# A change to a kernel

A Trainium2 kernel in raw Bass. Each change is traced through the code before it is run; then its result is given, and at the end why.

## The inputs

From the reference program:

~~~python
kernel_name = 'mk_perceiver_d2_seqx_r2_3d34b5'
~~~

The reference program's inputs, by name, type and shape:

~~~text
x: float32 [8, 64, 512]
ctx_1024: float32 [8, 1601, 512]
L0_xattn_q_w: float32 [512, 512]
L0_xattn_q_b: float32 [512]
L0_xattn_k_w: float32 [512, 512]
L0_xattn_k_b: float32 [512]
L0_xattn_v_w: float32 [512, 512]
L0_xattn_v_b: float32 [512]
L0_xattn_o_w: float32 [512, 512]
L0_xattn_o_b: float32 [512]
L0_attn_Wq: float32 [512, 1024]
L0_attn_Wk: float32 [512, 1024]
L0_attn_Wv: float32 [512, 1024]
L0_attn_Wo: float32 [1024, 512]
L0_attn_bo: float32 [512]
L0_ffn_w_gate: float32 [1408, 512]
L0_ffn_w_up: float32 [1408, 512]
L0_ffn_w_down: float32 [512, 1408]
L1_xattn_Wq: float32 [512, 512]
L1_xattn_bq: float32 [512]
L1_xattn_Wk: float32 [512, 512]
L1_xattn_bk: float32 [512]
L1_xattn_Wv: float32 [512, 512]
L1_xattn_bv: float32 [512]
L1_xattn_Wo: float32 [512, 512]
L1_xattn_bo: float32 [512]
L1_xattn_rel_k_table: float32 [65, 32]
L1_xattn_rel_v_table: float32 [65, 32]
L1_attn_ln1_g: float32 [512]
L1_attn_ln1_b: float32 [512]
L1_attn_ln2_g: float32 [512]
L1_attn_ln2_b: float32 [512]
L1_attn_time_decay: float32 [512]
L1_attn_time_first: float32 [512]
L1_attn_time_mix_k: float32 [512]
L1_attn_time_mix_v: float32 [512]
L1_attn_time_mix_r: float32 [512]
L1_attn_att_Wk: float32 [512, 512]
L1_attn_att_Wv: float32 [512, 512]
L1_attn_att_Wr: float32 [512, 512]
L1_attn_att_Wo: float32 [512, 512]
L1_attn_cm_k: float32 [512]
L1_attn_cm_r: float32 [512]
L1_attn_ffn_Wk: float32 [2048, 512]
L1_attn_ffn_Wr: float32 [512, 512]
L1_attn_ffn_Wv: float32 [512, 2048]
L1_ffn_Win: float32 [512, 64]
L1_ffn_bin_: float32 [64]
L1_ffn_W1: float32 [64, 16]
L1_ffn_b1: float32 [64, 16]
L1_ffn_W2: float32 [64, 16]
L1_ffn_b2: float32 [64]
L1_ffn_Wout: float32 [64, 512]
L1_ffn_bout: float32 [512]
~~~

## The kernel

This version passes the check below. Parts that the changes do not touch are left out, as marked.

~~~python
from contextlib import ExitStack
import numpy as np
import concourse.bass as bass
from concourse import mybir
from concourse.alu_op_type import AluOpType as ALU
ACT = mybir.ActivationFunctionType
AX = mybir.AxisListType
F32 = mybir.dt.float32
F32R = mybir.dt.float32r
U32 = mybir.dt.uint32
P = 128
B, SQ, D = 8, 64, 512
SK = 1601
TOK = B * SQ
NT = TOK // P
# ... lines 16 to 39 left out
    def tensor(self, name, shape, dt=F32):
        t = self.nc.alloc_sbuf_tensor_at(name, shape, dt, offset=self.at)
        self.placed[name] = (self.at, shape)
        self.at += -(-4 * int(np.prod(shape[1:])) // 32) * 32
        return t
# ... lines 45 to 47 left out
def over(ap, axis, n):
# ... lines 49 to 51 left out
    return wide.broadcast_to(shape)
class Norm:
# ... lines 54 to 72 left out
    def pool(self, pool, t):
# ... lines 74 to 77 left out
        nc.gpsimd.tensor_tensor(self.rstd[:, t:t + 1], self.rstd[:, t:t + 1], self.half[:, t:t + 1], ALU.pow).then_inc(self.rstd_ready, 1)
    def tensor(self, pe, t, bank, src, ident):
        pe.wait_ge(self.tile_ready, t + 1)
        for c in range(KC):
            last = self.nc.tensor.transpose(bank[:, c * P:(c + 1) * P], src[:, t, c * P:(c + 1) * P], ident)
        last.then_inc(self.transposed, 1)
    def scalar(self, act, t, bank, xt):
        act.wait_ge(self.transposed, t + 1)
        self.nc.scalar.copy(xt[:, :, t * P:(t + 1) * P], bank.rearrange("p (c n) -> p c n", c=KC)).then_inc(self.xt_ready, 1)
def linear_to_tokens(nc, bank, xt, t, w, n0, n1, chunks=KC):
# ... lines 88 to 91 left out
def linear_to_features(nc, bank, w, g, xt, chunks=KC):
# ... lines 93 to 95 left out
def local_projections(nc, sem, s):
    with ExitStack() as ctx:
# ... lines 98 to 101 left out
        kvx = sb("kvx", [P, KC, TOK])
# ... lines 103 to 110 left out
        bank = s.bank
# ... lines 112 to 165 left out
        def _(act):
            for t in range(NT):
                nm.scalar(act, t, bank(t), s.XT)
            for t in range(NT):
                act.wait_ge(kt_ps, t + 1)
                nc.scalar.copy(s.KT[:, 0:KC, t * P:(t + 1) * P],
                               bank(t).rearrange("p (g n) -> p g n", g=KC)).then_inc(kq_in, 1)
            act.wait_ge(bq_zero, 1)
            for t in range(NT):
                act.wait_ge(qt_ps, t + 1)
                for h in range(4):
                    rows = slice(32 * h, 32 * h + 32)
                    for b in range(2):
                        nc.scalar.copy(s.BQ[rows, h // 2:HP:2, 2 * t + b, (h % 2) * SQ:(h % 2 + 1) * SQ],
# ... lines 180 to 211 left out
def small_attention(nc, sem, s, name, dh, scale, mask, w_out, out_bias, prefetch, at, nm, pt_at=None, beside=None):
    with ExitStack() as ctx:
# ... lines 214 to 221 left out
        oT = sb("oT", [P, groups, TOK])
# ... lines 223 to 225 left out
        pt_ps, pt_out, o_ps, o_out, y_ps, x_done = (sem(name + n) for n in ("pt_ps", "pt_out", "o_ps", "o_out", "y_ps", "x_done"))
        xb_ready, dv = sem(name + "xb_ready"), sem(name + "dve_step")
        bank = s.bank
# ... lines 229 to 234 left out
        def _(pe):
# ... lines 236 to 264 left out
            def project(t):
                pe.wait_ge(o_out, t + 1)
                if t >= 2:
                    pe.wait_ge(x_done, t - 1)
                linear_to_tokens(nc, bank(6 + t % 2), oT, t, s.w[w_out], 0, D, groups).then_inc(y_ps, 1)
# ... lines 270 to 280 left out
        def _(dve):
            ch = Chain(dve, dv)
            def residual(t):
                dve.wait_ge(xb_ready, NT)
                dve.wait_ge(y_ps, t + 1)
                nc.vector.tensor_tensor(s.X[:, t, :], bank(6 + t % 2), s.X[:, t, :], ALU.add).then_inc(x_done, 1)
                dve.wait_ge(x_done, t + 1)
                nm.moments(ch, t, s.X)
            def soften(t):
# ... lines 290 to 293 left out
                if mask:
                    m = s.mask[:].unsqueeze(1).unsqueeze(1).broadcast_to([P, 2, HP, SQ])
# ... lines 296 to 299 left out
                last = nc.vector.tensor_tensor(sc[:, t % 2], both, mx[:, t % 2].unsqueeze(3).broadcast_to([P, 2, HP, SQ]),
                                               ALU.subtract)
                last.then_inc(shifted, 1)
            def weigh(t):
# ... lines 304 to 308 left out
                nc.vector.tensor_tensor(pr[:, t % 2].rearrange("p h b k -> p b h k"), sc[:, t % 2],
                                        sm[:, t % 2].unsqueeze(3).broadcast_to([P, 2, HP, SQ]),
# ... lines 311 to 331 left out
        def _(act):
# ... lines 333 to 336 left out
            for t in range(NT):
# ... lines 338 to 344 left out
                nc.scalar.copy(pT[:, t % 2].rearrange("p h n -> p (h n)"),
                               s.PS[:, 2:4, :].rearrange("p b n -> p (b n)")).then_inc(pt_out, 1)
                act.wait_ge(o_ps, t + 1)
                nc.scalar.copy(oT[:, :, t * P:(t + 1) * P].rearrange("p g (b q) -> p b g q", b=2),
# ... lines 349 to 361 left out
def split_product(nc, bank, parts, chunks=KC):
# ... lines 363 to 369 left out
def self_projections(nc, sem, s, nm):
    with ExitStack() as ctx:
        bq_zero = sem("bq1_zero")
        names = "k_ps k_out q_ps q_out v_ps v_out xt_hi xt_lo k_hi k_lo q_hi q_lo v_hi v_lo"
        S = {n: sem("b3_" + n) for n in names.split()}
        bank = s.bank
# ... lines 376 to 378 left out
        xt_hi = Region(nc, s.bias_at).tensor("xt1_hi", [P, KC, TOK], F32R)
# ... lines 380 to 413 left out
        def _(act):
            def rounded(n, g):
                nc.scalar.copy(hi[n][:, :, group(g)], whole[n][:, :, group(g)]).then_inc(S[n + "_hi"], 1)
# ... lines 417 to 419 left out
            for t in range(NT):
                nm.scalar(act, t, bank(t), s.XT)
                nc.scalar.copy(xt_hi[:, :, group(t)], bank(t).rearrange("p (c n) -> p c n", c=KC)).then_inc(S["xt_hi"], 1)
# ... lines 423 to 430 left out
            for g in range(HP):
                rounded("v", g)
                act.wait_ge(S["q_ps"], g + 1)
                for h in range(2):
                    rows = slice(64 * h, 64 * h + 64)
                    nc.scalar.copy(s.BQ[rows, g, :, h * SQ:(h + 1) * SQ],
# ... lines 437 to 461 left out
class Fp4:
    EXPONENT = 0x7F800000
    MAGIC = 1.5 * 2.0 ** 22
    def __init__(self, nc, sem, region, name, width, stages):
# ... lines 466 to 468 left out
        self.scale, self.inverse = tensors("scale", F32, width // BLOCK), region.tensor(name + "_inverse", [P, width // BLOCK])
        self.divided, self.rounded, self.done = (sem(name + "_" + n) for n in ("divided", "rounded", "done"))
    def divide(self, dve, ch, n, x):
        nb, r, v = x.shape[1], n % self.stages, self.nc.vector
        if n >= self.stages:
            dve.wait_ge(self.done, n - self.stages + 1)
        sc, inv = self.scale[r][:, 0:nb], self.inverse[:, 0:nb]
        q, magic = self.q[r][:, 0:nb * BLOCK], self.magic[r][:, 0:nb * BLOCK]
        ch.link(v.tensor_reduce(sc, x, AX.X, ALU.max, apply_absolute_value=True))
        ch.link(v.tensor_scalar(sc, sc, float(np.float32(1 / 6)), 1e-12, ALU.mult, ALU.max))
        ch.link(v.reciprocal(inv, sc))
        ch.link(v.tensor_scalar(inv, inv, 1.0 - 2.0 ** -23, None, ALU.mult))
        ch.link(v.tensor_tensor(q.rearrange("p (n j) -> p n j", j=BLOCK), x, inv.unsqueeze(2).broadcast_to([P, nb, BLOCK]), ALU.mult))
        ch.link(v.tensor_scalar(magic.bitcast(U32), q.bitcast(U32), self.EXPONENT, None, ALU.bitwise_and))
        v.tensor_scalar(magic, magic, 1.0, self.MAGIC, ALU.max, ALU.mult).then_inc(self.divided, 1)
# ... lines 484 to 489 left out
    def join(self, eng, ops, n, x):
        nb, r = x.shape[1], n % self.stages
        eng.wait_ge(self.rounded, 2 * n + 2)
        ops.tensor_tensor(x, self.q[r][:, 0:nb * BLOCK].rearrange("p (n j) -> p n j", j=BLOCK),
                                     self.scale[r][:, 0:nb].unsqueeze(2).broadcast_to([P, nb, BLOCK]), ALU.mult).then_inc(self.done, 1)
def blocks(ap):
    return ap.rearrange("p (n j) -> p n j", j=BLOCK)
class WeightRounding:
# ... lines 498 to 502 left out
    def __init__(self, nc, sem, region, s):
# ... lines 504 to 508 left out
        self.inverse = region.tensor("fp4w_inverse", [P, 2, nb])
# ... lines 510 to 523 left out
    def vector(self, dve, ch, count):
        v = self.nc.vector
        for n in range(self.started, min(self.started + count, self.CHUNKS), 2):
# ... lines 527 to 534 left out
            sc, inv = self.scale[n // 2 % len(self.scale)][:], self.inverse[:]
# ... lines 536 to 540 left out
            for k in range(2):
                if n + k >= self.STAGES:
                    self.wait_joined(dve, n + k - self.STAGES)
                v.tensor_tensor(blocks(self.q[(n + k) % self.STAGES][:]), self.chunk(n + k),
                                inv[:, k].unsqueeze(2).broadcast_to([P, self.WIDTH // BLOCK, BLOCK]), ALU.mult).then_inc(self.divided, 1)
# ... lines 546 to 566 left out
    def join(self, ops, n):
        return ops.tensor_tensor(self.chunk(n), blocks(self.q[n % self.STAGES][:]),
                                 self.scale_of(n).unsqueeze(2).broadcast_to([P, self.WIDTH // BLOCK, BLOCK]), ALU.mult)
# ... lines 570 to 579 left out
def fp4_layer(nc, sem, s, nm, after):
# ... lines 581 to 594 left out
    hT = raw.tensor("hT", [P, IC, TOK])
    fp4 = Fp4(nc, sem, raw, "fp4", INNER, 3)
    load_wd, dv, turned, turned_out = sem("load_wd"), sem("b5_dve_step"), sem("b5_turned"), sem("b5_turned_out")
    g_ps, u_ps, silu_done, h_done, y_ps, x_done = (sem("b5_" + n) for n in ("g_ps", "u_ps", "silu", "h_done", "y_ps", "x_done"))
    bank = s.bank
# ... lines 600 to 629 left out
    with nc.Block() as block:
# ... lines 631 to 646 left out
        def _(dve):
            ch = Chain(dve, dv)
            def divide(n):
                name, j, x = chunks[n]
                if name == "x":
                    dve.wait_ge(nm.tile_ready, j + 1)
                elif name == "d":
                    dve.wait_ge(load_wd, 16)
                else:
                    dve.wait_ge(h_done, NP * (j + 1))
                fp4.divide(dve, ch, n, x)
# ... lines 658 to 666 left out
            def residual(t):
                dve.wait_ge(y_ps, t + 1)
                nc.vector.tensor_tensor(s.X[:, t, :], s.X[:, t, :], bank(6 + t % 2), ALU.add).then_inc(x_done, 1)
                dve.wait_ge(x_done, t + 1)
                after.moments(ch, t, s.X)
            divide(X0), divide(X0 + 1), divide(X0 + 2), join(X0), divide(X0 + 3), join(X0 + 1), divide(D0), join(X0 + 2)
            divide(D0 + 1), join(X0 + 3), product(0), divide(D0 + 2), join(D0), product(1), divide(D0 + 3), join(D0 + 1)
            product(2), divide(H0), join(D0 + 2), product(3), join(D0 + 3), product(4), join(H0), product(5), divide(H0 + 1)
            product(6), product(7), join(H0 + 1), product(8), divide(H0 + 2), residual(0), product(9), join(H0 + 2)
            product(10, 11), divide(H0 + 3), residual(1), join(H0 + 3)
# ... lines 677 to 682 left out
        def _(act):
            def empty(ks):
                for k in ks:
                    to = groups[k][1]
                    act.wait_ge(turned, k + 1)
                    nc.scalar.copy(to, bank(k % 2)[:, 0:to.shape[1] * P].rearrange("p (c n) -> p c n", n=P)).then_inc(turned_out, 1)
# ... lines 689 to 699 left out
        def _(pe):
# ... lines 701 to 708 left out
            for kind, k in ORDER:
# ... lines 710 to 720 left out
                else:
                    pe.wait_ge(turned_out, ends[H0 + k])
                    if k >= 2:
                        pe.wait_ge(x_done, k - 1)
                    linear_to_tokens(nc, bank(6 + k % 2), hT, k, wdT, 0, D, IC).then_inc(y_ps, 1)
# ... lines 726 to 738 left out
PAIRS = 4 * OCT
# ... lines 740 to 743 left out
VISITS = [(b, c) for b in range(B) for c in range(NCH)]
# ... lines 745 to 758 left out
UNITS = [[u for c in range(NCH) for u in units_of_visit(b * NCH + c)] for b in range(B - 1)]
LAST = (B - 1) * NCH
# ... lines 761 to 776 left out
def period(p):
# ... lines 778 to 781 left out
    if p == B:
# ... lines 783 to 787 left out
    else:
        order = "trps"
        pairs = LAST_PAIR_SLOTS if p == B - 1 else PAIR_SLOTS
        turns = lambda j: (13, 14, 15, 16)[j] if j < 4 else pairs[j // 4 - 1] + j % 4
        weighs = lambda kt: pairs[kt // 2]
        scored, spread = ((21, 25, 29, 33, 39, 41, 47, 49), 45) if p == B - 1 else ((23, 28, 33, 38, 43, 48, 54, 56), 52)
# ... lines 794 to 810 left out
PERIODS = [(p, p - 1, period(p)) for p in range(B + 1)]
def cross_attention(nc, sem, s, nm, after, after2):
    rel_scr = nc.dram_tensor("rel_scr", [B, PAIRS, P, SKEW], F32, kind="Internal").ap()
    p_scr = nc.dram_tensor("p_scr", [PAIRS, P, SKEW], F32, kind="Internal").ap()
    bank = s.bank
# ... lines 816 to 827 left out
    qT = m.tensor("qT", [P, KC, TOK])
    s.YT = m.tensor("YT", [P, KC, TOK])
    vbias = m.tensor("vbias", [P, D])
    spread = m.tensor("spread", [P, OCT * P])
    inverse, inverse_rows = m.tensor("inverse", [P, PAIRS]), m.tensor("inverse_rows", [PAIRS, P])
# ... lines 833 to 848 left out
    names = ("l_small zeroed p_zeroed one_set q_ps q_out v_hi v_lo k_hi k_lo dve_step bias_ready relk_ready "
             "split_hi split_lo k_ps v_ps k_out_act k_out_dve v_out rel_ps rel_out_act rel_out_dve "
             "s_ps corrected s_out peaked exped t_ps et_out pv_done r_ps r_out inverted normed e_stored near_loaded "
             "biased y_ps added").split()
    S = {n: sem("x_" + n) for n in names}
# ... lines 854 to 907 left out
    with nc.Block() as block:
        @block.sync
        def _(sp):
# ... lines 911 to 922 left out
            for b in range(B):
# ... lines 924 to 929 left out
            for p, ba, items in PERIODS:
                if p == B:
                    sp.wait_ge(S["s_ps"], len(S_JOBS) * B)
                    sp.dma_start(s.w3o[:], s.dram["w3o"]).then_inc(s.loaded["w3o"], 16)
                    sp.dma_start(s.b3o[:], s.dram["b3o"].partition_broadcast(P)).then_inc(s.loaded["b3o"], 16)
                for c in range(NCH):
# ... lines 936 to 940 left out
                    if c == 3 and p + 1 < B:
# ... lines 942 to 947 left out
        def _(pool):
# ... lines 949 to 951 left out
            for q in range(len(VISITS)):
# ... lines 953 to 956 left out
                nc.gpsimd.tensor_tensor(ctx_hi[r][:, :, 0:n], ctx_raw[r][:, :, 0:n],
                                        one[:].unsqueeze(1).broadcast_to([P, KC, n]), ALU.mult).then_inc(S["split_hi"], 1)
# ... lines 959 to 968 left out
        def _(pe):
# ... lines 970 to 1017 left out
            def scores(b, job):
# ... lines 1019 to 1023 left out
                if b == 0 and job == 0:
                    pe.wait_ge(S["rel_out_act"], 2 * B)
                    pe.wait_ge(S["rel_out_dve"], 2 * B)
# ... lines 1027 to 1034 left out
            def turn(b, j):
                last_batch = b == B - 1
                dst = bank((BANK_T, 0, 1)[j % 3] if last_batch else BANK_T)
                if j == 0:
                    pe.wait_ge(S["r_out"], 2 * b)
                    if last_batch:
                        pe.wait_ge(S["s_out"], 4 * B * len(S_JOBS))
# ... lines 1042 to 1073 left out
            def spread_inverse(b, step):
                if step == 0:
                    pe.wait_ge(S["et_out"], T_GROUPS * (b + 1))
                    pe.wait_ge(S["inverted"], b + 1)
                    last = nc.tensor.transpose(bank(BANK_T)[0:PAIRS, 0:P], inverse[:], s.ident[:])
# ... lines 1079 to 1084 left out
            def output(t):
                pe.wait_ge(s.loaded["w3o"], 16)
                pe.wait_ge(S["normed"], 2 * t + 2)
                pe.wait_ge(S["s_out"], 4 * B * len(S_JOBS))
                if t >= 2:
                    pe.wait_ge(S["added"], t - 1)
                linear_to_tokens(nc, bank(2 + t % 2), s.YT, t, s.w3o, 0, D).then_inc(S["y_ps"], 1)
            for p, ba, items in PERIODS:
                for kind, k in items:
                    if kind == "u":
                        half_unit(UNITS[p][k // 2], k % 2)
                        if p == 0 and k % 2 and k // 2 < B:
# ... lines 1097 to 1108 left out
        def _(act):
# ... lines 1110 to 1117 left out
            for g in range(KC):
                nc.scalar.copy(wk_hi[:, g], raw_k[:, g]).then_inc(S["k_hi"], 1)
# ... lines 1120 to 1127 left out
            def relative_copy(b):
# ... lines 1129 to 1131 left out
                for r in range(2):
                    nc.scalar.copy(rel_out[b % 2][:, :, r, :],
                                   bank(r)[:, 0:OCT * SKEW].rearrange("p (o k) -> p o k", o=OCT)).then_inc(S["rel_out_act"], 1)
            def turned(b, j):
                kt = j // 2
                n = EDGE if kt == KT_TILES else keys_of_tile(kt)[1]
                src = bank((BANK_T, 0, 1)[j % 3] if b == B - 1 else BANK_T)
# ... lines 1139 to 1141 left out
                nc.scalar.copy(ET[0:n, j % ET_RING, :], src[0:n, :]).then_inc(S["et_out"], 1)
            def exponentials(b):
                act.wait_ge(S["peaked"], b + 1)
                if b >= 1:
                    act.wait_ge(S["inverted"], b)
# ... lines 1147 to 1149 left out
            def inverse_copy(b, step):
                act.wait_ge(S["r_ps"], 2 * b + step + 1)
                if step == 0:
                    nc.scalar.copy(inverse_rows[:], bank(BANK_T)[0:PAIRS, 0:P]).then_inc(S["r_out"], 1)
                else:
                    if b >= 1:
                        act.wait_ge(S["normed"], b)
                    nc.scalar.copy(spread[:], bank(BANK_T)[:, 0:OCT * P]).then_inc(S["r_out"], 1)
            for p, ba, items in PERIODS:
                for kind, k in items:
                    if kind == "u" and k % 2:
# ... lines 1161 to 1163 left out
                        if p == 0 and k // 2 < B:
# ... lines 1165 to 1172 left out
        def _(dve):
# ... lines 1174 to 1184 left out
            ch.add(v.tensor_tensor(relk[:, 0:SKEW - 1], relk[:, 0:SKEW - 1],
                                   relk[:, SKEW - 1:SKEW].broadcast_to([P, SKEW - 1]), ALU.subtract))
# ... lines 1187 to 1216 left out
            def score_copies(b, job):
# ... lines 1218 to 1228 left out
                if b == 0 and job == 0:
                    for r in range(2):
                        dve.wait_ge(rel_stored[r], 16 * (B // 2))
# ... lines 1232 to 1242 left out
            def invert(b):
                dve.wait_ge(S["exped"], PAIRS * (b + 1))
                if b >= 1:
                    dve.wait_ge(S["r_ps"], 2 * b - 1)
                v.reciprocal(inverse[:], total[:]).then_inc(S["inverted"], 1)
# ... lines 1248 to 1252 left out
            def add_output(t):
                dve.wait_ge(S["biased"], t + 1)
                dve.wait_ge(S["y_ps"], t + 1)
# ... lines 1256 to 1264 left out
            for p, ba, items in PERIODS:
                for kind, k in items:
                    if kind == "u" and k % 2:
# ... lines 1268 to 1272 left out
                        if p == 0 and k // 2 < B:
# ... lines 1274 to 1276 left out
                    elif kind == "t" and k == 6:
                        invert(ba)
# ... lines 1279 to 1285 left out
    m = Region(nc, s.after_base)
    s.x0, s.vecs, s.fwr = m.tensor("x0", [P, NT, D]), m.tensor("vecs", [P, len(VECS), KC]), m.tensor("fwr", [P, KC, D])
    s.after_x0 = m.at
    s.aw = {n: m.tensor(n, [P, KC, D]) for n in ("awk", "awv", "awr", "awo")}
    s.after_aw = m.at
    s.w3o, s.b3o = m.tensor("w3o", [P, KC, D]), m.tensor("b3o", [P, D])
    s.late = {"w3o": s.w3o, "b3o": s.b3o, "vecs": s.vecs, "fwr": s.fwr, **s.aw}
    s.late_end = m.at
    s.b8 = Region(nc, nc.sbuf_usable_end // 32 * 32 - 4 * HC * KC * P)
    s.fwk_at = s.b8.at
    s.fwk = s.b8.tensor("fwk", [P, HC, KC, P])
def cross_output(nc, sem, s, nm, nm2):
    last = NT - 1
    dv = sem("b8_dve_step")
    y_ps, x_done = (sem("b8_" + n) for n in ("y_ps", "x_done"))
    out = s.bank(4)
    with nc.Block() as block:
        @block.sync
        def _(sp):
            sp.dma_start(s.fwk[:], s.dram["fwk"]).then_inc(s.loaded["fwk"], 16)
        @block.tensor
        def _(pe):
            linear_to_tokens(nc, out, s.YT, last, s.w3o, 0, D).then_inc(y_ps, 1)
        @block.gpsimd
        def _(pool):
            nm.pool(pool, last)
            nm2.pool(pool, last)
        @block.vector
        def _(dve):
            ch = Chain(dve, dv)
            dve.wait_ge(y_ps, 1)
            nc.vector.tensor_tensor(s.X[:, last, :], s.X[:, last, :], out, ALU.add).then_inc(x_done, 1)
            dve.wait_ge(x_done, 1)
            nm.moments(ch, last, s.X)
            nm.apply(dve, last, s.X, s.x0)
            dve.wait_ge(nm.tile_ready, NT)
            nm2.moments(ch, last, s.x0)
            nm2.apply(dve, last, s.x0, s.XN)
VECS = ("ln1_g", "ln1_b", "mix_k", "mix_v", "mix_r", "first", "decay", "ln2_g", "ln2_b", "cm_k", "cm_r")
PADDED = SQ + 1
PAST = -1e38
RESET = -2e38
class Turned:
    def __init__(self, nc, sem, s, name, vec, gain, bias):
        self.nc, self.s, self.gain, self.bias = nc, s, vec(gain), vec(bias)
        self.turned, self.ready, self.diff = (sem(name + n) for n in ("turned", "ready", "diff"))
    def tensor(self, pe, nm):
        s = self.s
        pe.wait_ge(nm.tile_ready, NT)
        for c in range(KC):
            for t in range(NT):
                last = self.nc.tensor.transpose(s.bank(c)[:, t * P:(t + 1) * P], s.XN[:, t, c * P:(c + 1) * P], s.ident[:])
            last.then_inc(self.turned, 1)
    def scalar(self, act, xa):
        for c in range(KC):
            act.wait_ge(self.turned, c + 1)
            self.nc.scalar.activation(xa[:, c, :, 1:], self.s.bank(c).rearrange("p (b q) -> p b q", b=B), ACT.Identity,
                                      bias=self.bias[:, c:c + 1], scale=self.gain[:, c:c + 1]).then_inc(self.ready, 1)
    def pool(self, pool, xa, diff):
        self.nc.gpsimd.memset(xa[:, :, :, 0:1], 0.0).then_inc(self.diff, 1)
        pool.wait_ge(self.diff, 1)
        for c in range(KC):
            pool.wait_ge(self.ready, c + 1)
            self.nc.gpsimd.tensor_tensor(diff[:, c], xa[:, c, :, 1:], xa[:, c, :, 0:SQ], ALU.subtract).then_inc(self.diff, 1)
    def vector(self, dve, xa, diff, mixes, mixed):
        for mix, out in mixes:
            for c in range(KC):
                dve.wait_ge(self.diff, c + 2)
                self.nc.vector.scalar_tensor_tensor(out[:, c], diff[:, c], mix[:, c:c + 1], xa[:, c, :, 0:SQ],
                                                    ALU.mult, ALU.add).then_inc(mixed, 1)
def time_mix(nc, sem, s, nm, after):
    m = Region(nc, s.after_aw)
    vec = lambda n: s.vecs[:, VECS.index(n), :]
    w = s.aw
    batched = lambda n: m.tensor(n, [P, KC, B, SQ])
    padded = lambda n: m.tensor(n, [P, KC, B, PADDED])
    xa, diff = padded("xa"), batched("diff")
    xk, xv, xr = batched("xk"), batched("xv"), batched("xr")
    kp, vp, gate, top, fade = padded("kp"), padded("vp"), batched("gate"), padded("top"), padded("fade")
    p3, p4 = padded("pow_past"), padded("pow_now")
# ... lines 1366 to 1378 stand in the diff
    with nc.Block() as block:
        @block.tensor
        def _(pe):
            tr.tensor(pe, nm)
            flat = lambda x, c: x[:, c].rearrange("p b q -> p (b q)")
            split = lambda x: x.rearrange("p (b q) -> p b q", b=B)
            pe.wait_ge(s.loaded["awk"], 16)
            pe.wait_ge(tr.ready, KC)
            for c in range(KC):
                pe.wait_ge(S["mixed"], c + 1)
                for o in range(KC):
                    last = nc.tensor.matmul(bank(4 + o), w["awk"][:, c, o * P:(o + 1) * P], flat(xk, c), start=(c == 0), stop=(c == KC - 1))
                    if c == KC - 1:
                        last.then_inc(S["k_ps"], 1)
            pe.wait_ge(s.loaded["awv"], 16)
            pe.wait_ge(S["mixed"], 2 * KC)
            for o in range(KC):
                linear_to_features(nc, bank(o), w["awv"], o, xv[:].rearrange("p c b q -> p c (b q)")).then_inc(S["v_ps"], 1)
            pe.wait_ge(s.loaded["awr"], 16)
            pe.wait_ge(S["mixed"], 3 * KC)
            pe.wait_ge(S["k_in"], KC)
            def receptance(o):
                pe.wait_ge(S["v_in"], o + 1)
                linear_to_features(nc, bank(o), w["awr"], o, xr[:].rearrange("p c b q -> p c (b q)")).then_inc(S["r_ps"], 1)
            def add(out, x, y):
                nc.tensor.matmul(out, s.ident[:], x, start=True, stop=False)
# ... lines 1405 to 1411 stand in the diff
            def add_num(o):
                if o >= 2:
                    pe.wait_ge(S["gated"], o - 1)
                pe.wait_ge(S["num_pool"], 2 * o + 2)
                pe.wait_ge(S["num_part"], o + 1)
                add(split(bank(6 + o % 2)), num[:, o], out_now[:, o, :, 1:]).then_inc(S["num_ps"], 1)
            receptance(0), add_den(0), add_num(0), receptance(1), add_den(1), add_num(1), receptance(2), add_den(2)
            receptance(3), add_num(2), add_den(3), add_num(3)
            pe.wait_ge(S["gate_in"], KC)
            pe.wait_ge(s.loaded["awo"], 16)
            for c in range(KC):
                pe.wait_ge(S["gated"], c + 1)
                for t in range(NT):
                    last = nc.tensor.matmul(bank(t), gate[:, c].rearrange("p b q -> p (b q)")[:, t * P:(t + 1) * P], w["awo"][:, c, :],
                                            start=(c == 0), stop=(c == KC - 1))
                    if c == KC - 1:
                        last.then_inc(S["y_ps"], 1)
        @block.scalar
        def _(act):
            act.wait_ge(s.loaded["vecs"], 16)
            nc.scalar.activation(wpos[:], vec("decay"), ACT.Exp).then_inc(S["decay_exp"], 1)
            tr.scalar(act, xa)
            split = lambda b: b.rearrange("p (b q) -> p b q", b=B)
            for o in range(KC):
                act.wait_ge(S["k_ps"], o + 1)
                nc.scalar.copy(kp[:, o, :, 1:], split(bank(4 + o))).then_inc(S["k_in"], 1)
            act.wait_ge(S["biases"], 1)
            for o in range(KC):
                act.wait_ge(S["top_done"], 2 * o + 2)
                col = lambda x: x[:, o:o + 1]
                powers = ((p3[:, o, :, 1:], 1.0, col(wpos)), (p4[:, o, :, 1:], -1.0, col(wneg)),
                          (p1[:, o], 1.0, col(vec("first"))), (p2[:, o], -1.0, col(nfirst)))
                for x, sign, bias in powers:
                    nc.scalar.activation(x, step_of_k[:, o], ACT.Relu, scale=sign, bias=bias).then_inc(S["rectified"], 1)
                for k, (x, _, _) in enumerate(powers):
                    act.wait_ge(S["rectified"], 4 * o + k + 1)
                    nc.scalar.activation(x, x, ACT.Exp, scale=-1.0).then_inc(S["exps"], 1)
                act.wait_ge(S["v_ps"], o + 1)
                nc.scalar.copy(vp[:, o, :, 1:], split(bank(o))).then_inc(S["v_in"], 1)
            for o in range(KC):
                act.wait_ge(S["r_ps"], o + 1)
                nc.scalar.activation(gate[:, o], split(bank(o)), ACT.Sigmoid).then_inc(S["gate_in"], 1)
        @block.gpsimd
        def _(pool):
# ... lines 1456 to 1466 stand in the diff
        def _(dve):
            ch = Chain(dve, S["dve_step"])
            v = nc.vector
            dve.wait_ge(s.loaded["vecs"], 16)
            dve.wait_ge(S["decay_exp"], 1)
            ch.link(v.tensor_scalar(wneg[:], wpos[:], -1.0, None, ALU.mult))
            v.tensor_scalar(nfirst[:], vec("first"), -1.0, None, ALU.mult).then_inc(S["biases"], 1)
            for o in range(KC):
                ch.add(v.tensor_copy(row(fade[:, o]), wneg[:, o:o + 1].broadcast_to([P, B * PADDED])))
            ch.sync()
            ch.link(v.memset(fade[:, :, :, 0:1], RESET))
            tr.vector(dve, xa, diff, ((vec("mix_k"), xk), (vec("mix_v"), xv), (vec("mix_r"), xr)), S["mixed"])
            dve.wait_ge(S["pads"], 4)
            def exponents(o):
                dve.wait_ge(S["k_in"], o + 1)
                v.tensor_tensor_scan(row(top[:, o]), row(fade[:, o]), row(kp[:, o]), PAST, ALU.add, ALU.max).then_inc(S["top_done"], 1)
                dve.wait_ge(S["top_done"], 2 * o + 1)
                v.tensor_tensor(step_of_k[:, o], kp[:, o, :, 1:], top[:, o, :, 0:SQ], ALU.subtract).then_inc(S["top_done"], 1)
            def sums(o):
                dve.wait_ge(S["exps"], 4 * o + 4)
                ch.link(v.tensor_tensor_scan(row(sum_1[:, o]), row(p3[:, o]), row(p4[:, o]), 0.0, ALU.mult, ALU.add))
                v.tensor_tensor(den[:, o % 2], p1[:, o], sum_1[:, o, :, 0:SQ], ALU.mult).then_inc(S["den_part"], 1)
                dve.wait_ge(S["num_pool"], 2 * o + 2)
                ch.link(v.tensor_tensor_scan(row(sum_v[:, o]), row(p3[:, o]), row(top[:, o]), 0.0, ALU.mult, ALU.add))
                v.tensor_tensor(num[:, o], p1[:, o], sum_v[:, o, :, 0:SQ], ALU.mult).then_inc(S["num_part"], 1)
            def invert(o):
# ... lines 1493 to 1506 stand in the diff
                dve.wait_ge(S["x_done"], t + 1)
                after.moments(ch, t, s.x0)
                if t >= 1:
                    after.apply(dve, t - 1, s.x0, s.XN)
            after.apply(dve, NT - 1, s.x0, s.XN)
def channel_mix(nc, sem, s, nm, after):
    m = Region(nc, s.after_x0)
    vec = lambda n: s.vecs[:, VECS.index(n), :]
    fwk = s.fwk
    fwk_lo, fwk_hi = s.b8.rounded("fwk"), m.tensor("fwk_hi", [P, HC, KC, P], F32R)
    grouped = lambda x: x.rearrange("p g c n -> p g (c n)")
    hidden, hidden_lo = grouped(fwk[:]), grouped(fwk_lo[:])
    hidden_hi = grouped(fwk_hi[:])
    fwv, fwv_hi = m.tensor("fwv", [P, HC, D]), m.tensor("fwv_hi", [P, HC, D], F32R)
    fwv_lo = m.rounded("fwv")
    xa, diff = m.tensor("xa2", [P, KC, B, PADDED]), m.tensor("diff2", [P, KC, B, SQ])
    xr, gate = m.tensor("xr2", [P, KC, B, SQ]), m.tensor("gate2", [P, NT, D])
    over = Region(nc, s.xn_at)
    xk, xk_hi = over.tensor("xk2", [P, KC, B, SQ]), over.tensor("xk2_hi", [P, KC, B, SQ], F32R)
    xk_lo = over.rounded("xk2")
    y, one = xr, m.tensor("one2", [P, 1])
    s.kan = {n: m.tensor(n, shape) for n, shape in (("win", [P, KC, P]), ("wout", [P, D]), ("kan", [P, 3 * KAN_I // 2 + 2]), ("bout", [P, D]))}
    assert m.at <= s.fwk_at, m.at - s.fwk_at
    tr = Turned(nc, sem, s, "b10_", vec, "ln2_g", "ln2_b")
    S = {n: sem("b10_" + n) for n in ("l_v mixed k_hi k_lo x_hi x_lo h_ps relu squared h_hi h_lo one v_split r_ps gate_in kv_ps "
                                      "x_sum x_done dve_step").split()}
    bank = s.bank
    flat = lambda x: x.rearrange("p c b q -> p c (b q)")
    AHEAD = 4
    with nc.Block() as block:
        @block.sync
        def _(sp):
            sp.dma_start(fwv[:], s.dram["fwv"]).then_inc(S["l_v"], 16)
            for n, t in s.kan.items():
                src = s.dram[n].partition_broadcast(P) if n == "bout" else s.dram[n]
                sp.dma_start(t[:], src).then_inc(s.loaded["kan"], 16)
        @block.gpsimd
        def _(pool):
            nc.gpsimd.memset(one[:], 1.0).then_inc(S["one"], 1)
            tr.pool(pool, xa, diff)
            pool.wait_ge(S["one"], 1)
            pool.wait_ge(S["l_v"], 16)
            for g in range(HC):
                nc.gpsimd.tensor_tensor(fwv_hi[:, g], fwv[:, g], one[:].broadcast_to([P, D]), ALU.mult).then_inc(S["v_split"], 1)
                pool.wait_ge(S["v_split"], 2 * g + 1)
                nc.gpsimd.tensor_tensor(fwv_lo[:, g], fwv[:, g], fwv_hi[:, g].bitcast(F32), ALU.subtract).then_inc(S["v_split"], 1)
            for t in range(NT):
                nc.gpsimd.tensor_tensor(s.X[:, t, :], s.X[:, t, :], s.x0[:, t, :], ALU.add).then_inc(S["x_sum"], 1)
            for t in range(NT):
                after.pool(pool, t)
        @block.tensor
        def _(pe):
            tr.tensor(pe, nm)
            pe.wait_ge(s.loaded["fwr"], 16)
            pe.wait_ge(tr.ready, KC)
            for c in range(KC):
                pe.wait_ge(S["mixed"], c + 1)
                for t in range(NT):
                    last = nc.tensor.matmul(bank(t), flat(xr[:])[:, c, t * P:(t + 1) * P], s.fwr[:, c, :], start=(c == 0), stop=(c == KC - 1))
                    if c == KC - 1:
                        last.then_inc(S["r_ps"], 1)
            pe.wait_ge(S["x_lo"], KC)
            for g in range(HC):
                pe.wait_ge(S["k_lo"], g + 1)
                if g >= 4:
                    pe.wait_ge(S["relu"], g - 3)
                k = 0
                for w, x in ((fwk_hi[:], xk_hi[:]), (fwk_hi[:], xk_lo[:]), (fwk_lo[:], xk_hi[:])):
                    for c in range(KC):
                        last = nc.tensor.matmul(bank(4 + g % 4), w[:, g, c, :], flat(x)[:, c], start=(k == 0), stop=(k == 3 * KC - 1))
                        k += 1
                last.then_inc(S["h_ps"], 1)
            pe.wait_ge(S["v_split"], 2 * HC)
            pe.wait_ge(S["h_hi"], HC)
            for t in range(NT):
                k = 0
                for x, w in ((hidden_hi, fwv_hi[:]), (hidden_hi, fwv_lo[:]), (hidden_lo, fwv_hi[:])):
                    if k == 2 * HC:
                        pe.wait_ge(S["h_lo"], HC)
                    for g in range(HC):
# ... lines 1587 to 1590 left out
        def _(act):
            tr.scalar(act, xa)
            act.wait_ge(s.loaded["fwk"], 16)
            def key_weights(g):
                nc.scalar.copy(fwk_hi[:, g], fwk[:, g]).then_inc(S["k_hi"], 1)
# ... lines 1596 to 1603 left out
            for c in range(KC):
                act.wait_ge(S["mixed"], KC + c + 1)
                nc.scalar.copy(xk_hi[:, c], xk[:, c]).then_inc(S["x_hi"], 1)
# ... lines 1607 to 1622 left out
        def _(dve):
# ... lines 1624 to 1646 left out
            for t in range(NT):
# ... lines 1648 to 1652 left out
                v.tensor_tensor(s.X[:, t, :], s.X[:, t, :], out, ALU.add).then_inc(S["x_done"], 1)
                dve.wait_ge(S["x_done"], t + 1)
                after.moments(ch, t, s.X)
                after.apply(dve, t, s.X, s.XN)
def kan_layer(nc, sem, s, nm):
# ... lines 1658 to 1663 left out
    unit, inner, acc = m.tensor("unit", [P, TOK]), m.tensor("inner", [P, 3, TOK]), m.tensor("acc", [P, TOK])
    S = {n: sem("b11_" + n) for n in "u_ps unit inner acc xb y_ps x_done stored".split()}
    bank = s.bank
    with nc.Block() as block:
        @block.sync
        def _(sp):
            for t in range(NT):
                sp.wait_ge(S["x_done"], t + 1)
# ... lines 1672 to 1679 left out
        def _(pe):
# ... lines 1681 to 1686 left out
            for t in range(NT):
                nc.tensor.matmul(bank(t), acc[:, t * P:(t + 1) * P], wout[:], start=True, stop=True).then_inc(S["y_ps"], 1)
# ... lines 1689 to 1700 left out
        def _(dve):
# ... lines 1702 to 1709 left out
            for t in range(NT):
                dve.wait_ge(S["xb"], t + 1)
                dve.wait_ge(S["y_ps"], t + 1)
                nc.vector.tensor_tensor(s.X[:, t, :], s.X[:, t, :], bank(t), ALU.add).then_inc(S["x_done"], 1)
class Shared:
    pass
def perceiver_kernel(nc, dram, out):
    s = Shared()
    s.dram, s.out = dram, out
    with ExitStack() as kept:
        sem = lambda name: kept.enter_context(nc.semaphore(name))
        s.PS = kept.enter_context(nc.psum_tensor("PS", [P, 8, D], F32))
        s.bank = lambda i: s.PS[:, i, :]
# ... lines 1723 to 1725 left out
        s.XN, s.XT = m.tensor("XN", [P, NT, D]), m.tensor("XT", [P, KC, TOK])
# ... lines 1727 to 1738 left out
        s.KT, s.V = m.tensor("KT", [P, HP, TOK]), m.tensor("V", [P, NT, 2 * D])
        s.BQ = m.tensor("BQ", [P, HP, B, P])
# ... lines 1741 to 1766 left out
def layouts(i):
# ... lines 1768 to 1772 left out
    a = {
        "x": by_chunk(i["x"].reshape(TOK, D)),
# ... lines 1775 to 1780 left out
        "ctx64": by_chunk(ctx[:, :SQ].reshape(TOK, D).T),
# ... lines 1782 to 1787 left out
    ctx_t = ctx.transpose(0, 2, 1).reshape(B, KC, P, SK).transpose(0, 2, 1, 3)
    whole = ctx_t[..., FIRST_CH:].reshape(B, P, KC, NCH - 1, CH).transpose(0, 3, 1, 2, 4)
# ... lines 1790 to 1817 left out
def kernel(**inputs):
# ... lines 1819 to 1827 left out
    return r.results[0]["out_x"].transpose(1, 0, 2).reshape(B, SQ, D)
~~~

## The check

Each version is built for the chip and then run in the instruction-level simulator with its race detector on. The run must end, and the outputs must be finite and agree with the reference within bounds. A version can fail by a data race, a semaphore race, a deadlock, NaN or inf, wrong values, a read of memory that it has not written, or a refusal by the build. The simulator fills memory that was never written with NaN and refuses most reads of bytes that still belong to an earlier tile.

## Change 1, to the kernel above

~~~diff
--- before.py
+++ after.py
@@ -1366,13 +1366,13 @@
     over_xn = Region(nc, s.xn_at)
     p1, p2 = over_xn.tensor("pow_out_past", [P, KC, B, SQ]), over_xn.tensor("pow_out_now", [P, KC, B, SQ])
     wneg, wpos, nfirst = (m.tensor(n, [P, KC]) for n in ("wneg", "wpos", "nfirst"))
-    den = m.tensor("den", [P, 2, B, SQ])
+    den, minus_one = m.tensor("den", [P, 2, B, SQ]), m.tensor("minus_one", [P, 1])
     assert m.at <= s.fwk_at, m.at - s.fwk_at
     sum_v, sum_1 = kp, fade
     step_of_k, num, out_now, inverse = diff, diff, xa, xk
     tr = Turned(nc, sem, s, "b9_", vec, "ln1_g", "ln1_b")
     names = ("mixed k_ps v_ps r_ps k_in v_in gate_in pads dve_step decay_exp biases top_done rectified "
-             "exps num_pool den_part num_part den_ps num_ps inverted gated y_ps x_done").split()
+             "exps num_pool den_part num_part den_ps num_ps inverted inverted_pool minus_one gated y_ps x_done").split()
     S = {n: sem("b9_" + n) for n in names}
     bank = s.bank
     row = lambda ap: ap.rearrange("p b q -> p (b q)")
@@ -1405,7 +1405,7 @@
                 return nc.tensor.matmul(out, s.ident[:], y, start=False, stop=True)
             def add_den(o):
                 if o >= 2:
-                    pe.wait_ge(S["inverted"], o - 1)
+                    pe.wait_ge(S["inverted_pool" if o % 2 else "inverted"], 1)
                 pe.wait_ge(S["exps"], 4 * o + 4)
                 pe.wait_ge(S["den_part"], o + 1)
                 add(split(bank(4 + o % 2)), den[:, o % 2], p2[:, o]).then_inc(S["den_ps"], 1)
@@ -1456,11 +1456,19 @@
             for x, v in ((kp, PAST), (vp, 0.0), (p3, 0.0), (p4, 0.0)):
                 nc.gpsimd.memset(x[:, :, :, 0:1], v).then_inc(S["pads"], 1)
             tr.pool(pool, xa, diff)
+            nc.gpsimd.memset(minus_one[:], -1.0).then_inc(S["minus_one"], 1)
+            def invert(o):
+                pool.wait_ge(S["den_ps"], o + 1)
+                nc.gpsimd.tensor_tensor(row(inverse[:, o]), row(den[:, o % 2]), minus_one[:].broadcast_to([P, TOK]), ALU.pow).then_inc(S["inverted_pool"], 1)
             for o in range(KC):
+                if o == 3:
+                    pool.wait_ge(S["minus_one"], 1)
+                    invert(1)
                 pool.wait_ge(S["exps"], 4 * o + 4)
                 pool.wait_ge(S["v_in"], o + 1)
                 nc.gpsimd.tensor_tensor(row(top[:, o]), row(p4[:, o]), row(vp[:, o]), ALU.mult).then_inc(S["num_pool"], 1)
                 nc.gpsimd.tensor_tensor(out_now[:, o, :, 1:], p2[:, o], vp[:, o, :, 1:], ALU.mult).then_inc(S["num_pool"], 1)
+            invert(3)
             for t in range(NT):
                 after.pool(pool, t)
         @block.vector
@@ -1493,14 +1501,14 @@
                 dve.wait_ge(S["den_ps"], o + 1)
                 v.reciprocal(row(inverse[:, o]), bank(4 + o % 2)).then_inc(S["inverted"], 1)
             def divide(o):
-                dve.wait_ge(S["inverted"], o + 1)
+                dve.wait_ge(S["inverted_pool" if o % 2 else "inverted"], o // 2 + 1)
                 dve.wait_ge(S["num_ps"], o + 1)
                 ch.link(v.tensor_tensor(row(inverse[:, o]), bank(6 + o % 2), row(inverse[:, o]), ALU.mult))
                 dve.wait_ge(S["gate_in"], o + 1)
                 v.tensor_tensor(gate[:, o], gate[:, o], inverse[:, o], ALU.mult).then_inc(S["gated"], 1)
             for o in range(KC):
                 exponents(o)
-            sums(0), invert(0), sums(1), invert(1), sums(2), invert(2), divide(0), sums(3), divide(1), invert(3), divide(2), divide(3)
+            sums(0), invert(0), sums(1), divide(0), sums(2), invert(2), sums(3), divide(1), divide(2), divide(3)
             for t in range(NT):
                 dve.wait_ge(S["y_ps"], t + 1)
                 v.tensor_tensor(s.x0[:, t, :], s.x0[:, t, :], bank(t), ALU.add).then_inc(S["x_done"], 1)
~~~

### Trace

1. The diff, hunk by hunk.
 - Allocation: `minus_one` [P, 1] is placed after `den` [P, 2, B, SQ]. Semaphores `inverted_pool` and `minus_one` are added.
 - PE `add_den`: for o = 2 the wait becomes `inverted` >= 1. For o = 3 it becomes `inverted_pool` >= 1. The banks are 4 and 5.
 - Pool: a memset of `minus_one`, then an `invert(o)` that reads `den[:, o % 2]` and `minus_one` and writes `inverse[:, o]`. It is called for o = 1 before the o = 3 products and for o = 3 after them.
 - DVE: `divide` selects the semaphore by parity with threshold o // 2 + 1. The order changes, and `invert(1)` and `invert(3)` leave DVE.

2. Space. The one new tensor takes 32 bytes after rounding. The growth is small and the assert against `s.fwk_at` stands after it, but the total cannot be formed from what is printed.

3. Legality of the pool instruction. Its operands are `inverse` (which is `xk`), `den` and `minus_one`, all SBUF tensors from `m.tensor`. The Trainium skill's PSUM page states that GpSimd can never touch PSUM, and none of these is in PSUM. The shapes are [P, 512], [P, 512] and [P, 1] broadcast to TOK = 512. `ALU.pow` on gpsimd already appears in `Norm.pool`. `minus_one` is written by the memset and guarded by `pool.wait_ge(S["minus_one"], 1)`, which also covers the later `invert(3)`. The operands are legal and written.

4. Does any wait hang?
 - PE order is receptance(0), den(0), num(0), receptance(1), den(1), num(1), receptance(2), den(2), receptance(3), num(2), den(3), num(3).
 - DVE runs sums(0), invert(0), sums(1), divide(0). `divide(0)` needs `inverted` 1, `num_ps` 1 and `gate_in` 1. `gate_in` comes from ACT after its powers loop, which needs `top_done` from `exponents` (already run), `v_ps` and `r_ps` 1. None of these needs a later DVE step.
 - den(2) needs `inverted` 1, which invert(0) gives, and `den_part` 3 from sums(2). sums(2) ends on `num_pool` 6, which pool reaches before `invert(1)`.
 - Pool `invert(1)` needs `den_ps` 2, which den(1) gives. den(3) then needs `inverted_pool` 1 and `den_part` 4.
 - num(2) needs `gated` 1 from divide(0). num(3) needs `gated` 2 from divide(1), which needs `inverted_pool` 1 and `num_ps` 2.
 - Pool `invert(3)` waits for `den_ps` 4, and divide(3) for `inverted_pool` 2. There is no cycle.

5. Are the semaphore counts right? `inverted` now gets two increments: o = 0 gives 1 and o = 2 gives 2. divide(0) waits for 1 and divide(2) for 2. `inverted_pool` gets 1 from o = 1 and 2 from o = 3, and divide(1) and divide(3) wait for 1 and 2. Each semaphore has one incrementing engine. The thresholds match.

6. PSUM banks 4 and 5. den(2) rewrites bank 4, and its wait on `inverted` 1 means invert(0) has read it. den(3) rewrites bank 5, which no engine now reads after den(1). Nothing collides there, but the lack of a reader raises the question in step 7.

7. Does the pool invert the full denominator? The full value is formed by `add(split(bank(4 + o % 2)), den[:, o % 2], p2[:, o])`, so bank = den + p2. DVE's `v.reciprocal(row(inverse[:, o]), bank(4 + o % 2))` reads that sum. The pool's `invert` waits for `den_ps` but reads `row(den[:, o % 2])`. The only printed writer of those SBUF bytes is `v.tensor_tensor(den[:, o % 2], p1[:, o], sum_1[:, o, :, 0:SQ], ALU.mult)`. No printed line brings bank 5 back into `den`. For o = 1 and o = 3 the term p2 is therefore missing.

8. What values does the partial term take? `sum_1` comes from a scan over rows of 65 with multiplier `p3` and addend `p4`, starting at 0.0. The pads are set by `(p3, 0.0), (p4, 0.0)` at column 0 of each batch, and ACT writes only columns `1:`. At column 0 the state is 0 * previous + 0 = 0, for each of the 8 batches. `den` takes columns 0:SQ, so at q = 0 it holds p1 * 0. `p1` is exp(-relu(...)), which is finite, so den is exactly 0 there in every partition. The pool then computes 0 to the power -1, which is inf. In `divide(1)` the bank 7 numerator times inf gives inf or NaN, then `gate`, then the `awo` matmuls spread it into banks 0 to 3 and `s.x0`. This holds on every schedule.

9. Is the pool's read of `den[:, 1]` ordered against its next writer? `sums(3)` on DVE writes `den[:, 1]`. Its preceding waits are `num_pool` 6 in sums(2), `den_ps` 3 in invert(2) and `exps` 16. `num_pool` 6 comes before pool `invert(1)`, and `den_ps` 3 needs only `inverted` 1. No DVE wait on `inverted_pool` precedes that write, because divide(1) stands after sums(3). Previously the only reader was PE, covered by `den_ps`. The pool read and the DVE write are therefore unordered, which is a second and real fault.

10. Which comes first in time? The pool's pow starts once `num_pool` is 6 and `den_ps` is 2. After `num_pool` 6, DVE still has the `sum_v` scan, the num product, invert(2) (behind `den_ps` 3) and the `sum_1` scan before it writes `den[:, 1]`. The pow over 512 elements is ahead of that write on ordinary timing, so the inf is produced before the racing access.

11. The remaining access is the write of `inverse[:, 1]`, which is `xk`. PE's matmuls over `xk` are earlier than den(1), and matmuls complete in program order by the Trainium skill's TensorE page, so `den_ps` 2 covers them. This closes.

12. Weighing. The exact zero at q = 0 gives inf on every schedule, at the pool's first inversion. The race on `den[:, 1]` is also real but is met only at the later DVE write. A detector that reports before the values are judged would name the race instead. The forecast is a failure by inf, with the data race next.

Verdict before the run: it produces NaN or inf (chance of passing: 2 in 100).

### Result

The version failed with a data race.

~~~text
RaceCondition: Single-core race (core 0)
WRITE(den_13503) without proper synchronization with prior op READ(den_13503) which is Pool instruction #231, but this WRITE is only synchronized with Pool instructions through #230.
Prior Instruction I-13766 :  PL TensorTensor wait:S[b9_den_ps]>=2 out=[dt.float32@xk_13488_set+512:[[2048, 128], [1, 512]]] in=[dt.float32@den_13503_set+512:[[1024, 128], [1, 512]], dt.float32@minus_one_13504_set:[[1, 128], [0, 512]]] op=AluOpType.pow  update:S[b9_inverted_pool]++1
Current Instruction I-13881 : DVE TensorTensor wait:S[b9_dve_step]>=14 out=[dt.float32@den_13503_set+512:[[1024, 128], [1, 512]]] in=[dt.float32@pow_out_past_13498_set+1536:[[2048, 128], [1, 512]], dt.float32@fade_13495_set+1560:[[2080, 128], [65, 8], [1, 64]]] op=AluOpType.mult  update:S[b9_den_part]++1
~~~

## Trying a fix

Step 9 found it: Pool I-13766 reads `den[:, 1]`, and DVE I-13881, `sums(3)`, overwrites it knowing Pool only through #230, not #231. `sums(3)` must wait for `inverted_pool` 1. Steps 7 and 8 hold too: Pool must add `p2` in SBUF before its pow.

~~~diff
--- before.py
+++ after.py
@@ -1460,5 +1460,7 @@
             def invert(o):
                 pool.wait_ge(S["den_ps"], o + 1)
-                nc.gpsimd.tensor_tensor(row(inverse[:, o]), row(den[:, o % 2]), minus_one[:].broadcast_to([P, TOK]), ALU.pow).then_inc(S["inverted_pool"], 1)
+                nc.gpsimd.tensor_tensor(row(inverse[:, o]), row(den[:, o % 2]), row(p2[:, o]), ALU.add).then_inc(S["minus_one"], 1)
+                pool.wait_ge(S["minus_one"], o // 2 + 2)
+                nc.gpsimd.tensor_tensor(row(inverse[:, o]), row(inverse[:, o]), minus_one[:].broadcast_to([P, TOK]), ALU.pow).then_inc(S["inverted_pool"], 1)
             for o in range(KC):
                 if o == 3:
@@ -1493,4 +1495,6 @@
             def sums(o):
                 dve.wait_ge(S["exps"], 4 * o + 4)
+                if o == 3:
+                    dve.wait_ge(S["inverted_pool"], 1)
                 ch.link(v.tensor_tensor_scan(row(sum_1[:, o]), row(p3[:, o]), row(p4[:, o]), 0.0, ALU.mult, ALU.add))
                 v.tensor_tensor(den[:, o % 2], p1[:, o], sum_1[:, o, :, 0:SQ], ALU.mult).then_inc(S["den_part"], 1)
~~~

The wait puts the `den[:, 1]` overwrite after Pool's read, and `invert(1)` needs nothing from `sums(3)`, so no cycle arises. The sum is 1 at q = 0, since `p2` is 1 there, which removes the inf. `minus_one` counts 1, 2 and 3, all on Pool. No space is added. The remaining risk is the accuracy of pow or a hazard in left-out lines; a pass is likely. Chance of passing: 90 in 100.

The patched version passed the check.

The run confirms that the race is gone and the outputs agree; neither hunk was run alone, and the patched version was not run on a chip. It cures both faults and keeps odd inversions on Pool. "Pool must add `p2`" is too strong: another engine could move bank 5's sum into SBUF. "`sums(3)` must wait for `inverted_pool` 1" is too strong as well: only its write of `den[:, 1]` has to follow Pool's read, and in the patched version a wait for `minus_one` 2, the add's count, would order that. `den(3)`'s `inverted_pool` wait is now redundant.

## Why change 1 failed

The deciding rule is the message's: a write must be synchronized with an earlier read of the same bytes on another engine. Before the change, PE alone read `den`, and DVE's `den_ps` waits covered it.

The second rule is that an inversion needs the whole denominator.

A chip is exposed too: the Trainium skill's architecture page calls unsynchronized concurrent access a real hazard. The missing `p2` spoils the result there whatever the timing (not run).

The trace in hindsight. Step 9 had the exact pair and the missing wait. Its remark that `den_ps` 3 "needs only `inverted` 1" is false, since den(2) also waits for `exps` 12 and `den_part` 3, but none of these follows the pow.

The ranking in steps 10 and 12 went wrong. Step 10 said "the inf is produced before the racing access", and the forecast rested on that, as if a non-finite intermediate would stop the run when it appears. Nothing printed says so. The check says that the race detector is on during the run and that outputs must be finite, which can be judged at the end. The race needs no bad timing either, so it is as certain under the detector as the inf. Step 12 named this possibility and then ranked against it.

Steps 7 and 8 hold by the code: `p2` is missing, and `den` is exactly 0 at q = 0, so the pow should give inf (not run by itself). The patched version adds `p2` before the pow. Step 6 is right about banks 4 and 5; in the patched version bank 5's odd sums still have no reader.

To carry over. When an operation moves to another engine or takes its source from another buffer, check that the new source holds the same value, and that the next writer of those bytes is ordered after the new reader, by its own wait or through a chain of waits. Where both a race and bad values are found, do not rank the values first on timing alone if a race detector runs.
